# A change to a kernel

A Trainium2 kernel in raw Bass for eight cores. Each change is traced through the code before it is run; then its result is given, and at the end why.

## The inputs

From the reference program:

~~~python
kernel_name = 'mk_macaron_d1_jaxref_1024_676659'
def setup_inputs(seed: int = 0):
    np.random.seed(seed)
    _w = jnp.asarray
    def _L0_attn_setup():
        import jax, jax.numpy as jnp
        import numpy as np
        D_MODEL = 1024
        N_HEADS = 16
        HEAD_DIM = D_MODEL // N_HEADS
        WINDOW = 64
        HALF = WINDOW // 2
        CHUNK = WINDOW
        B, S = (4, 4096)
        key = jax.random.key(seed)
        ks = jax.random.split(key, 6)
        s = 0.02
        D = D_MODEL
        return {'x': jax.random.normal(ks[0], (B, S, D), jnp.float32), 'Wq': jax.random.normal(ks[1], (D, D), jnp.float32) * s, 'bq': jnp.zeros((D,), jnp.float32), 'Wk': jax.random.normal(ks[2], (D, D), jnp.float32) * s, 'bk': jnp.zeros((D,), jnp.float32), 'Wv': jax.random.normal(ks[3], (D, D), jnp.float32) * s, 'bv': jnp.zeros((D,), jnp.float32), 'Wo': jax.random.normal(ks[4], (D, D), jnp.float32) * s, 'bo': jnp.zeros((D,), jnp.float32)}
    _L0_attn_in = _L0_attn_setup()
    def _L0_ffn_setup():
        import jax, jax.numpy as jnp
        import numpy as np
        B, L, D = (2, 2048, 1024)
        E = 15
        H = D * 1
        K = 3
        T = 1.0
        key = jax.random.key(seed)
        ks = jax.random.split(key, 12)
        s = 0.02
        return {'x': jax.random.normal(ks[0], (B, L, D), dtype=jnp.float32), 'router_W': jax.random.normal(ks[1], (D, E), dtype=jnp.float32) * s, 'router_b': jnp.zeros((E,), dtype=jnp.float32), 'sW1': jax.random.normal(ks[2], (D, H), dtype=jnp.float32) * s, 'sb1': jnp.zeros((H,), dtype=jnp.float32), 'sW2': jax.random.normal(ks[3], (H, D), dtype=jnp.float32) * s, 'sb2': jnp.zeros((D,), dtype=jnp.float32), 'eW1': jax.random.normal(ks[4], (E, D, H), dtype=jnp.float32) * s, 'eb1': jnp.zeros((E, H), dtype=jnp.float32), 'eW2': jax.random.normal(ks[5], (E, H, D), dtype=jnp.float32) * s, 'eb2': jnp.zeros((E, D), dtype=jnp.float32)}
    _L0_ffn_in = _L0_ffn_setup()
    _d = {
        "L0_attn_x": _L0_attn_in["x"],
        "L0_attn_Wq": _L0_attn_in["Wq"],
        "L0_attn_bq": _L0_attn_in["bq"],
        "L0_attn_Wk": _L0_attn_in["Wk"],
        "L0_attn_bk": _L0_attn_in["bk"],
        "L0_attn_Wv": _L0_attn_in["Wv"],
        "L0_attn_bv": _L0_attn_in["bv"],
        "L0_attn_Wo": _L0_attn_in["Wo"],
        "L0_attn_bo": _L0_attn_in["bo"],
        "L0_ffn_router_W": _L0_ffn_in["router_W"],
        "L0_ffn_router_b": _L0_ffn_in["router_b"],
        "L0_ffn_sW1": _L0_ffn_in["sW1"],
        "L0_ffn_sb1": _L0_ffn_in["sb1"],
        "L0_ffn_sW2": _L0_ffn_in["sW2"],
        "L0_ffn_sb2": _L0_ffn_in["sb2"],
        "L0_ffn_eW1": _L0_ffn_in["eW1"],
        "L0_ffn_eb1": _L0_ffn_in["eb1"],
        "L0_ffn_eW2": _L0_ffn_in["eW2"],
        "L0_ffn_eb2": _L0_ffn_in["eb2"],
    }
    _x0 = _d["L0_attn_x"]
    _d["L0_attn_x"] = jax.random.normal(jax.random.fold_in(jax.random.key(seed), 1), (1, 16384, 1024), dtype=_x0.dtype)
    del _x0
    return _d
~~~

## The kernel

This version passes the check below. Parts that the changes do not touch are left out, as marked.

~~~python
import numpy as np
from contextlib import ExitStack
import concourse.bass as bass
import concourse.mybir as mybir
from concourse.bass_utils import run_bass_kernel_spmd
F32 = mybir.dt.float32
BF16 = mybir.dt.bfloat16
I32 = mybir.dt.int32
U32 = mybir.dt.uint32
AF = mybir.ActivationFunctionType
ALU = mybir.AluOpType
AX = mybir.AxisListType
P = 128
D = 1024
DC = 8
TOWN = 2048
HALO = 32
TX = TOWN + 2 * HALO
NE = 15
NH = 16
HD = 64
# ... lines 22 to 25 left out
SEQ = 16384
FAR = 1048576.0
CAP1, CAP3 = 512, 640
# ... lines 29 to 35 stand in the diff
class Sig:
    def __init__(self, es, nc, name, book):
        self.h = es.enter_context(nc.semaphore(name))
        self.n = 0
        self.book = book.setdefault(name, {})
    def up(self, key, by=1):
        self.n += by
        self.book[key] = self.n
        return self.h, by
# ... lines 45 to 48 left out
    def again(self, by=1):
        return self.h, by
    def at(self, key):
        return self.h, self.book.get(key, 1)
# ... lines 53 to 57 left out
    def at(self, off, shape, dt):
        self.k += 1
        return self.nc.alloc_sbuf_tensor_at(f"m{self.k}", shape, dt, offset=off).ap()
    def take(self, shape, dt):
        sz = 1
        for d in shape[1:]:
            sz *= d
        sz *= 2 if dt == BF16 else 4
        o = self.off
        self.off = (o + sz + 31) // 32 * 32
        return self.at(o, shape, dt)
def emit(nc, book):
# ... lines 70 to 91 left out
    zd3 = nc.dram_tensor("zd3", [TOWN + 1, D], BF16).ap()
    wb = nc.dram_tensor("wb", [NE + 1, 2, P, DC * D], BF16).ap()
    Yd1 = nc.dram_tensor("Yd1", [NB1 * P, D], F32).ap()
    Yd3 = nc.dram_tensor("Yd3", [NB3 * P, D], F32).ap()
    es = ExitStack()
    with es:
        def sig(name):
            return Sig(es, nc, name, book)
        A0 = 16512
        mem = Mem(nc, A0)
        R = mem.take([P, 17, D], F32)
# ... lines 103 to 105 left out
        zT = mem.take([P, DC, TX], BF16)
        XB0 = mem.off
        xb = [mem.take([P, D], BF16) for _ in range(4)]
# ... lines 109 to 111 left out
        H = mem.take([P, DC, 512], BF16)
        YS0 = mem.off
        Ys = [mem.take([P, D], F32) for _ in range(2)]
# ... lines 115 to 127 left out
        idx = mem.take([P, NBX], U32)
        flag = mem.take([P, 1], I32)
# ... lines 130 to 135 stand in the diff
        basE = mem.take([P, NE], F32)
        den = mem.take([P, 17], F32)
# ... lines 138 to 141 left out
        XB5 = R[:, 16, 0:512].bitcast(BF16)
        XT5 = R[:, 16, 512:1024].bitcast(BF16).rearrange("p (c t) -> p c t", t=P)
# ... lines 144 to 179 left out
        bank = [es.enter_context(nc.psum_tensor(f"bk{i}", [P, 512], F32)).ap() for i in range(8)]
        bankh = [b.bitcast(BF16) for b in bank]
# ... lines 182 to 189 left out
        swst = [sig(f"shared_w_written{m}") for m in range(2)]
        mvr = sig("ln_var_ready")
# ... lines 192 to 200 stand in the diff
        pfx = sig("prefix_ready")
        posd = sig("pos_done")
# ... lines 203 to 205 left out
        idr = sig("idx_ready")
# ... lines 207 to 211 left out
        gx = [sig(f"rows_gathered{i}") for i in range(5)]
        yst = [sig(f"y_stored{i}") for i in range(2)]
# ... lines 214 to 253 left out
        def load_wb(sy, tag):
            u = units[tag]
            _, e, m = tag
            if e == "s":
                sy.wait_ge(*swst[m - 1].at("end"))
                e = NE
            else:
                sy.wait_ge(*cvt[e].at("end"))
            if u - 4 in last_user:
                s, key = last_user[u - 4]
                sy.wait_ge(*s.at(key))
            sy.dma_start(ring[:, u % 4].rearrange("p c n -> p (c n)"), wb[e, m - 1]
                         ).then_inc(*wh[u % 4].up(u, 16))
        def keep_shared(sy, m):
            u = units[("p1", "s", m)]
            sy.wait_ge(*wl[u % 4].at(u))
            sy.dma_start(wb[NE, m - 1], ring[:, u % 4].rearrange("p c n -> p (c n)")
                         ).then_inc(*swst[m - 1].up("end", 16))
        def issue_w(g, tag, src):
# ... lines 273 to 276 left out
                s, key = last_user[u - 4]
                g.wait_ge(*s.at(key))
# ... lines 279 to 284 stand in the diff
                return 512 * g, w
            sh = (ps, "s")
            ge = early[-1]
            last_user[units[sh + (1,)]] = (m1d, (ps, "s", ge, 7))
            last_user[units[sh + (2,)]] = (m2d, (ps, "s", ge, len(groups[ge]) - 1, 1))
            lastsub = {}
            for i, (r, b0, nb) in enumerate(subs):
# ... lines 292 to 296 left out
            tseq, hseq, yseq = {}, {}, {}
            seq = []
            ng = len(groups)
            pieces = []
            for g in early:
                pieces += [("s1", g, dh) for dh in range(8)]
                pieces += [("s2", g, b, n) for b in range(len(groups[g])) for n in range(2)]
            def piece(turned):
                if pieces and groups[pieces[0][1]][-1] <= turned:
                    seq.append(pieces.pop(0))
# ... lines 307 to 318 stand in the diff
            for r in range(NRA):
                seq.append(("ra", r))
                piece(nch)
            seq.append(("pos", 0))
            piece(nch)
            for r in range(NRB):
                seq.append(("rb", r))
                piece(nch)
# ... lines 327 to 359 left out
            xg = xb + [XB5]
# ... lines 361 to 394 left out
            for i in range(nsub):
                for b in range(subs[i][2]):
# ... lines 397 to 403 left out
            ybank = bank[4:7]
            def flat(t):
# ... lines 406 to 415 stand in the diff
                    n = hseq[("m1", i, dh)]
                    if n >= 2:
                        pe.wait_ge(*hr.at((ps, n - 2)))
                    for c in range(DC):
                        mm = pe.matmul(bank[2 + n % 2][:, 0:w], wt[:, c, dh * P:(dh + 1) * P],
                                       XT[:, c, 0:w] if subs[i][2] == 4 else XT5[:, c, :],
                                       start=(c == 0), stop=(c == DC - 1))
                    mm.then_inc(*(m1d.again() if again else m1d.up((ps, i, dh))))
            def mm2(pe, i, blocks, again=False):
                wt = wslot((ps, subs[i][0], 2))
# ... lines 426 to 428 left out
                for b in blocks:
                    for n in range(2):
# ... lines 431 to 433 left out
                        for c in range(DC):
                            mm = pe.matmul(ybank[q % 3], H[:, c, b * P:b * P + P],
                                           wt[:, c, 512 * n:512 * n + 512],
                                           start=(c == 0), stop=(c == DC - 1))
                        mm.then_inc(*(m2d.again() if again else m2d.up((ps, i, b, n))))
            def pe_prog(pe):
                cnt = pe.alloc_register(f"rows_of_expert_{ps}")
                for it in seq:
                    k = it[0]
                    if k == "t":
                        j = it[1]
                        n = tseq[it]
                        if j == 0 and load_x:
# ... lines 447 to 461 stand in the diff
                        mm.then_inc(*lgd.up((ps, j)))
                    elif k == "pos":
# ... lines 464 to 467 left out
                    elif k == "ivp":
# ... lines 469 to 472 left out
                        for q in range(TOPK):
                            mm = pe.matmul(invb, Ab[j % 2][:, q, :],
                                           Bb[j % 2][:, q].rearrange("p a b -> p (a b)"),
                                           start=(j == 0 and q == 0), stop=(j == nch - 1 and q == TOPK - 1))
                        mm.then_inc(*abd.up((ps, j)))
                    elif k == "s1":
                        _, g, dh = it
                        n = hseq[it]
# ... lines 481 to 487 stand in the diff
                        wt = wslot(sh + (1,))
                        for c in range(DC):
                            mm = pe.matmul(bank[2 + n % 2][:, 0:w], wt[:, c, dh * P:(dh + 1) * P],
                                           zT[:, c, c0:c0 + w], start=(c == 0), stop=(c == DC - 1))
                        mm.then_inc(*m1d.up((ps, "s", g, dh)))
                    elif k == "m1":
                        i = it[1]
                        r, _, nb = subs[i]
                        if not split:
                            mm1(pe, i, nb)
                        elif nb == 4:
                            if i == 0:
                                pe.wait_ge(*idr.at(ps))
                            pe.reg_load(cnt, nint[0:1, r:r + 1])
                            with pe.If_lt(cnt, 3 * P + 1):
                                mm1(pe, i, 3)
# ... lines 504 to 510 stand in the diff
                                mm1(pe, i, 1, True)
                    elif k == "s2":
                        _, g, b, n = it
                        q = yseq[it]
                        w = cn[groups[g][b]]
# ... lines 516 to 521 left out
                        for c in range(DC):
                            mm = pe.matmul(ybank[q % 3][0:w, :], H[:, c, b * P:b * P + w],
                                           wt[:, c, 512 * n:512 * n + 512], start=(c == 0), stop=(c == DC - 1))
                        mm.then_inc(*m2d.up((ps, "s", g, b, n)))
                    elif k == "m2":
                        _, i, b = it
                        if not split or (subs[i][2] == 4 and b < 3):
                            mm2(pe, i, [b])
                        else:
                            with pe.If_lt(cnt, (3 * P if subs[i][2] == 4 else 4 * P) + 1):
                                skipped(pe).then_inc(*m2d.up_all([(ps, i, b, n) for n in range(2)]))
                            with pe.Else():
                                mm2(pe, i, [b], True)
                    elif k == "gt":
                        _, i, b = it
                        n = tseq[it]
# ... lines 538 to 544 stand in the diff
                        mm.then_inc(*tdn.up((ps, n)))
                    elif k == "bt":
                        j = it[1]
# ... lines 548 to 558 stand in the diff
                                pe.wait_ge(*yev.at((ps, q - 3)))
                            pe.matmul(ybank[q % 3][0:cn[j], :], cwT[:, j % 2, 0:cn[j]],
                                      biasT[0:16, 512 * h2:512 * h2 + 512],
                                      start=True, stop=True).then_inc(*m2d.up((ps, "bi", j, h2)))
            def relu1(s, i, again=False):
                w = P * subs[i][2]
                for dh in range(8):
                    n = hseq[("m1", i, dh)]
                    s.wait_ge(*m1d.at((ps, i, dh)))
                    s.activation(H[:, dh, 0:w], bank[2 + n % 2][:, 0:w], AF.Relu,
                                 bias=eb1c[:, dh, subs[i][0]:subs[i][0] + 1]
                                 ).then_inc(*(hr.again() if again else hr.up((ps, n))))
            def act_prog(s):
                cnt = s.alloc_register(f"rows_of_expert_act_{ps}")
                if load_x:
                    for g in range(4):
                        s.dma_start(R[:, 4 * g:4 * g + 4, :],
                                    x[512 * g:512 * g + 512, :].rearrange("(j p) d -> p j d", p=P)
                                    ).then_inc(*xs[g].up("x", 16))
                    s.dma_start(R[0:2 * HALO, 16, :], x[TOWN:TX, :]).then_inc(*xs[4].up("x", 16))
                for it in seq:
                    k = it[0]
                    if k == "st":
# ... lines 582 to 602 stand in the diff
                        pt = bankh[n % 2].rearrange("p (c t) -> p c t", t=P)
                        s.copy(zT[:, :, j * P:j * P + cn[j]], pt[:, :, 0:cn[j]]).then_inc(*tev.up((ps, n)))
# ... lines 605 to 608 left out
                    elif k == "s1":
# ... lines 610 to 613 left out
                        s.activation(H[:, dh, 0:w], bank[2 + n % 2][:, 0:w], AF.Relu,
                                     bias=sb1c[:, dh:dh + 1]).then_inc(*hr.up((ps, n)))
                    elif k == "m1":
# ... lines 617 to 621 left out
                        else:
                            with s.If_lt(cnt, 4 * P + 1):
                                s.wait_ge(*m1d.at((ps, i, 7)))
                                s.nop().then_inc(*hr.up_all([(ps, hseq[("m1", i, dh)]) for dh in range(8)]))
                            with s.Else():
                                relu1(s, i, True)
                    elif k == "gt":
                        _, i, b = it
                        n = tseq[it]
                        s.wait_ge(*tdn.at((ps, n)))
                        if i == 0:
                            s.wait_ge(*idr.at(ps))
                        pt = bankh[n % 2].rearrange("p (c t) -> p c t", t=P)
                        s.copy(xt(i, b), pt).then_inc(*tev.up((ps, n)))
                    elif k == "bt":
                        j = it[1]
                        n = tseq[("bi", j)]
                        s.wait_ge(*tdn.at((ps, n)))
                        if j >= 2:
                            s.wait_ge(*m2d.at((ps, "bi", j - 2, 1)))
                        s.copy(cwT[:, j % 2, :], bankh[n % 2][0:16, 0:P]).then_inc(*tev.up((ps, n)))
            def dve_prog(v):
                def bce(t):
                    return t.unsqueeze(2).broadcast_to((P, nch, NE))
                if load_x:
# ... lines 647 to 662 left out
                    v.nop().then_inc(*cs.up("split"))
                for it in seq:
                    k = it[0]
                    if k == "st":
# ... lines 667 to 691 stand in the diff
                        for j in range(nch):
                            v.wait_ge(*lgd.at((ps, j)))
# ... lines 694 to 704 left out
                    elif k == "ra" and it[1] == 1:
# ... lines 706 to 713 left out
                        v.nop().then_inc(*lga.up(ps))
# ... lines 715 to 728 left out
                    elif k == "ra" and it[1] == 3:
# ... lines 730 to 747 left out
                        v.nop().then_inc(*pfx.up(ps))
# ... lines 749 to 760 left out
                    elif k == "rb" and it[1] == 0:
# ... lines 762 to 778 left out
                        v.nop().then_inc(*posr.up(ps))
# ... lines 780 to 804 left out
                    elif k == "ivd":
# ... lines 806 to 821 left out
                        v.nop().then_inc(*abr.up((ps, j)))
                    elif k == "idx":
# ... lines 824 to 830 left out
                        v.nop().then_inc(*idr.up(ps))
                    elif k == "cw":
# ... lines 833 to 845 left out
                        v.nop().then_inc(*cwr.up(ps))
# ... lines 847 to 855 left out
                    elif k == "m2":
                        _, i, b = it
                        yb = ybn[(i, b)]
                        if yb >= 2:
                            v.wait_ge(*yst[yb % 2].at((ps, yb - 2)))
# ... lines 861 to 874 left out
            def sp_prog(sy):
                if load_x:
                    sy.dma_start(Ys[1][0:1, :], bv).then_inc(*ldh.up("bv", 16))
                    sy.dma_start(Ys[1][1:2, :], bo).then_inc(*ldh.up("bo", 16))
                    sy.dma_start(cf, cft).then_inc(*ldh.up("cf", 16))
                    sy.dma_start(colc, colb).then_inc(*ldh.up("colc", 16))
                    sy.dma_start(rbb, rbias.partition_broadcast(P)).then_inc(*ldh.up("rbb", 16))
                    sy.dma_start(eb1c, eb1.rearrange("p (c e) -> p c e", e=NE)).then_inc(*ldh.up("end", 16))
                    sy.wait_ge(*cs.at("split"))
                    hz = Ys[0][0:1, 0:512].bitcast(BF16)
                    sy.dma_start(zd1[0:1, :], hz).then_inc(*ld2.up("z1", 16))
                    sy.dma_start(zd3[0:1, :], hz).then_inc(*ld2.up("z3", 16))
                    for row, home in ((0, 64), (1, 32)):
                        for q in range(3):
                            sy.dma_start(biasT[home + q:home + q + 1, :],
                                         XT[row:row + 1, 2 * q:2 * q + 2, :].rearrange("p a b -> p (a b)")
                                         ).then_inc(*ld2.up("end", 16))
# ... lines 892 to 898 stand in the diff
                    for r, m in ((0, 2), (1, 1), (1, 2)):
                        load_wb(sy, (ps, r, m))
                for i in range(nsub):
                    r, b0 = subs[i][0:2]
                    if not load_x and lastsub[r] == i and r + 2 <= NE and r + 2 not in DIRECT:
                        load_wb(sy, (ps, r + 2, 1) if r + 2 < NE else ("t", "s", 1))
                    for b in range(subs[i][2]):
                        yb = ybn[(i, b)]
                        sy.wait_ge(*yev.at((ps, yseq[("m2", i, b, 1)])))
                        sy.dma_start(Yd[P * (b0 + b):P * (b0 + b + 1), :],
                                     Ys[yb % 2]).then_inc(*yst[yb % 2].up((ps, yb), 16))
                    if not load_x and lastsub[r] == i and r + 2 <= NE and r + 2 not in DIRECT:
                        load_wb(sy, (ps, r + 2, 2) if r + 2 < NE else ("t", "s", 2))
# ... lines 912 to 931 stand in the diff
                    g.dma_start(maskb, masks).then_inc(*ld.up("mask", 16))
                    g.dma_start(biasT[0:NE, :], eb2).then_inc(*ld.up("eb2", 16))
                    g.dma_start(biasT[NE:NE + 1, :], sb2).then_inc(*ld.up("end", 16))
                for n, (tag, W) in enumerate(first_w):
# ... lines 936 to 941 stand in the diff
                gather(0)
                if load_x:
# ... lines 944 to 947 left out
                for i in range(nsub):
                    r = subs[i][0]
                    first, last = i == 0 or subs[i - 1][0] != r, lastsub[r] == i
                    if first and r + 1 < NE and (load_x or r + 1 in DIRECT):
# ... lines 952 to 966 left out
            with nc.If(fv > 0):
                with nc.Block(no_gpsimd_drain=True) as blk:
# ... lines 969 to 980 left out
                    def _(pe):
                        n = q = 0
                        for e in range(NE):
                            pe.wait_ge(*fbw.at((ps, e)))
                            for gi in range(ng):
                                c0, w = gcols(gi)
                                for dh in range(8):
                                    if n >= 2:
                                        pe.wait_ge(*fbh.at((ps, n - 2)))
                                    for c in range(DC):
                                        mm = pe.matmul(bank[2 + n % 2][:, 0:w],
                                                       ring[:, 2, c, dh * P:(dh + 1) * P],
                                                       zT[:, c, c0:c0 + w], start=(c == 0), stop=(c == DC - 1))
                                    mm.then_inc(*fbm1.up((ps, n)))
                                    n += 1
                                pe.wait_ge(*fbh.at((ps, n - 1)))
                                for b, j in enumerate(groups[gi]):
                                    for h2 in range(2):
                                        if q >= 3:
                                            pe.wait_ge(*fbr.at((ps, q - 3)))
                                        for c in range(DC):
                                            mm = pe.matmul(ybank[q % 3][0:cn[j], :], H[:, c, b * P:b * P + cn[j]],
                                                           ring[:, 3, c, 512 * h2:512 * h2 + 512], start=(c == 0), stop=(c == DC - 1))
                                        mm.then_inc(*fbm2.up((ps, e, j, h2)))
                                        q += 1
                    @blk.scalar
                    def _(s):
                        n = 0
                        for e in range(NE):
                            for gi in range(ng):
                                w = gcols(gi)[1]
                                for dh in range(8):
                                    s.wait_ge(*fbm1.at((ps, n)))
                                    s.activation(H[:, dh, 0:w], bank[2 + n % 2][:, 0:w], AF.Relu,
                                                 bias=eb1c[:, dh, e:e + 1]).then_inc(*fbh.up((ps, n)))
# ... lines 1016 to 1030 left out
        def attention(first_w, next_wb):
# ... lines 1032 to 1114 left out
            cvs = [("cv", e, m, c) for e in CONV_A for m in range(2) for c in (0, 2, 4, 6)]
            for s in range(8):
# ... lines 1117 to 1123 stand in the diff
                        b = 2 * s + 4 + i // 2
                        if b <= 15 or (b == 16):
                            fa += vitem(b)[i % 2:i % 2 + 1]
                    else:
                        if s + 2 <= 8:
                            fb += kitem(s + 2)[2 * (i - 4):2 * (i - 4) + 2]
# ... lines 1130 to 1141 stand in the diff
                        js = (2 * s + 8, 2 * s + 9)
                        if i < 6:
# ... lines 1144 to 1189 left out
            def pe_prog(pe):
                for it in seq:
                    k = it[0]
                    if k == "t2":
# ... lines 1194 to 1197 left out
                        for c in range(DC):
                            mm = pe.transpose(bk[:, c, 0:w], zs[j % 2][0:w, c * P:(c + 1) * P], ident[0:w, 0:w])
                        mm.then_inc(*fld.up(it))
                    elif k in ("K", "Q"):
# ... lines 1202 to 1209 left out
                        for c in range(DC):
                            mm = pe.matmul(bk[:, 0:w], wt[:, c, do * P:(do + 1) * P],
                                           zTg[g % 2][:, c, c0:c0 + w], start=(c == 0), stop=(c == DC - 1))
                        mm.then_inc(*fld.up(it))
# ... lines 1214 to 1238 left out
                    elif k == "sc":
# ... lines 1240 to 1263 left out
                        mm.then_inc(*scd.up(u))
                    elif k == "tr":
# ... lines 1266 to 1274 left out
                        mm.then_inc(*ptd.up(u))
                    elif k == "av":
# ... lines 1277 to 1284 left out
                        for part in range(2):
                            kn = P if part == 0 else 64
                            for e in (0, 2, 1, 3):
                                h = 4 * hq + e // 2 + 2 * (e % 2)
                                r0 = HD * (h % 2)
                                mm = pe.matmul(pc[r0:r0 + HD, e % 2, :],
# ... lines 1291 to 1293 left out
                        mm.then_inc(*avd.up(u))
            def act_prog(s):
                for it in seq:
                    k = it[0]
                    if k == "s2a":
# ... lines 1299 to 1302 left out
                        s.activation(rstd[0:w, a:b], mv[0:w, a:b, 1], AF.Sqrt,
                                     bias=epsc[0:w, :]).then_inc(*sdr.up(("a", js)))
                    elif k == "z2":
                        j = it[1]
                        w = P if j < 16 else 64
                        s.wait_ge(*nrr.at(("a", j)))
# ... lines 1309 to 1311 left out
                        s.activation(zs[j % 2][0:w, :], R[0:w, j, :], AF.Identity, bias=nmr[0:w, j:j + 1],
                                     scale=rstd[0:w, j:j + 1]).then_inc(*zr.up(("a", j)))
# ... lines 1314 to 1339 left out
                    elif k == "K":
# ... lines 1341 to 1345 left out
                        s.activation(KT[g % 3][:, do, 0:w], bank[6 + fseq[it] % 2][:, 0:w], AF.Identity,
                                     bias=bkc[:, do:do + 1]).then_inc(*fla.up(it))
                    elif k == "Q":
# ... lines 1349 to 1352 left out
                        s.activation(QT[g % 2][:, do, :], bank[6 + fseq[it] % 2][:, 0:256], AF.Identity,
                                     bias=bqc[:, do:do + 1], scale=0.125).then_inc(*fla.up(it))
# ... lines 1355 to 1366 left out
                    elif k == "tr":
# ... lines 1368 to 1371 left out
                        pt = bankh[4].rearrange("p (a h t) -> p a h t", a=2, t=P)
                        s.copy(PT[u % 2][:, 0], pt[:, 0])
                        s.copy(PT[u % 2][0:64, 1], pt[0:64, 1]).then_inc(*ptr.up(u))
# ... lines 1375 to 1383 left out
            def dve_prog(v):
                for it in seq:
                    k = it[0]
                    if k == "ca":
# ... lines 1388 to 1394 left out
                        v.nop().then_inc(*cmb.up(("a", (j, q))))
                    elif k == "s2a":
# ... lines 1397 to 1399 left out
                        for n, j in enumerate(js):
                            v.bn_stats(st6[0:w, n, 0, :], R[0:w, j, 0:512])
                            v.bn_stats(st6[0:w, n, 1, :], R[0:w, j, 512:1024])
                        v.drain()
                        for n, j in enumerate(js):
# ... lines 1405 to 1410 stand in the diff
                        a, b = js[0], js[-1] + 1
                        v.wait_ge(*sdr.at(("a", js)))
                        v.reciprocal(rstd[0:w, a:b], rstd[0:w, a:b])
                        v.drain()
                        v.scalar_tensor_tensor(out=nmr[0:w, a:b], in0=mv[0:w, a:b, 0], scalar=-1.0,
                                               in1=rstd[0:w, a:b],
                                               op0=ALU.mult, op1=ALU.mult)
                        v.drain()
                        ins = v.nop()
                        for j in js[:1]:
                            ins.then_inc(*nrr.up(("a", j)))
# ... lines 1422 to 1437 left out
                    elif k == "sc":
# ... lines 1439 to 1442 left out
                        for half in range(2):
                            ins = v.tensor_reduce(out=nmx[u % 2][:, 2 * half:2 * half + 2],
                                                  in_=sbk(u)[half][:, 0:384].rearrange("p (a b) -> p a b", b=192),
                                                  axis=AX.X, op=ALU.max, negate=True)
# ... lines 1447 to 1451 left out
            def pool_prog(g):
                for it in seq:
# ... lines 1454 to 1458 left out
                    elif k == "cg":
# ... lines 1460 to 1467 left out
                        g.indirect_dma_start(Yg[bf][0:w, :], None, Yd1, bass.IndirectOffsetOnAxis(
                            ap=Sc[0:w, q, j:j + 1], axis=0)).then_inc(*gy[bf].up(("a", (j, q)), 16))
# ... lines 1470 to 1484 left out
        def tail(groups, late):
# ... lines 1486 to 1517 left out
            def pe_prog(pe):
                for it in seq:
                    if it[0] == "sm1":
                        g = it[1]
                        for dh in range(8):
# ... lines 1523 to 1531 left out
                            mm.then_inc(*m1d.up(("t", n)))
                    elif it[0] == "sm2":
                        g = it[1]
                        pe.wait_ge(*hr.at(("t", hs[(g, 7)])))
                        for b in range(4):
                            for n in range(2):
# ... lines 1538 to 1547 left out
                                mm.then_inc(*m2d.up(("t", q)))
            def act_prog(s):
                for it in seq:
                    if it[0] == "sm1":
                        g = it[1]
                        for dh in range(8):
                            n = hs[(g, dh)]
                            s.wait_ge(*m1d.at(("t", n)))
                            s.activation(H[:, dh, :], bank[2 + n % 2], AF.Relu,
                                         bias=sb1c[:, dh:dh + 1]).then_inc(*hr.up(("t", n)))
            def dve_prog(v):
                for it in seq:
                    if it[0] == "c":
                        j = it[1]
                        for q in range(TOPK):
# ... lines 1563 to 1567 left out
                            v.nop().then_inc(*cmb.up(("t", n)))
# ... lines 1569 to 1623 left out
        groups, _ = ffn("p3", 16, [0, 1], CAP3, zd3, Yd3, NB3, subs3, False,
                        [], CONV_3, [], True)
        tail(groups, [2, 3])
def build_program():
    book = {}
# ... lines 1629 to 1706 left out
    return np.ascontiguousarray(np.concatenate(parts, axis=0)).reshape(1, SEQ, D).astype(np.float32)
~~~

## The check

Each version is built for the chip and then run in the instruction-level simulator with its race detector on. The run must end, and the outputs must be finite and agree with the reference within bounds. A version can fail by a data race, a semaphore race, a deadlock, NaN or inf, wrong values, a read of memory that it has not written, or a refusal by the build. The simulator fills memory that was never written with NaN and refuses most reads of bytes that still belong to an earlier tile.

## Change 1, to the kernel above

~~~diff
--- before.py
+++ after.py
@@ -29,7 +29,8 @@
 NB1, NB3 = NE * CAP1 // P, NE * CAP3 // P
 NBX = 80
 NRA, NRB, RA_EXP = 5, 3, 1
-CONV_1, CONV_A, CONV_3, DIRECT = (12, 13), (0, 1, 2, 3, 5, 6, 7, 8), (10, 11), (4, 9, 14)
+ST_A = 14
+CONV_1, CONV_A, CONV_3, DIRECT = (12, 13), (0, 1, 2, 3, 5, 6, 7, 9), (10,), (4, 8, 11, 14)
 C_ID, C_UP, C_IO, C_ON = 0, 128, 256, 384
 F_IO, F_VAL, F_INV, F_PIX, F_EPS = 0, 15, 32, 49, 50
 NCF = 52
@@ -130,6 +131,7 @@
         nint = mem.take([P, NE], I32)
         st6 = mem.take([P, 4, 2, 6], F32)
         mv = mem.take([P, 17, 2], F32)
+        mv3 = mem.take([P, 17, 2], F32)
         rstd = mem.take([P, 17], F32)
         nmr = mem.take([P, 17], F32)
         nbc = mem.take([P, NE], F32)
@@ -192,9 +194,10 @@
         sdr = sig("ln_std_ready")
         nrr = sig("ln_scale_ready")
         zr = sig("z_ready")
-        zst = [sig(f"z_stored{i}") for i in range(4)]
+        zst = [sig(f"z_stored{i}") for i in range(6)]
         tdn = sig("transposed")
         tev = sig("transposed_out")
+        tevd = sig("transposed_out_dve")
         lgd = sig("logits_done")
         lga = sig("logits_less_max")
         lge = sig("logits_exp")
@@ -279,6 +282,9 @@
             g.dma_start(ring[:, u % 4], src.rearrange("(c p) n -> p c n", p=P)).then_inc(*wl[u % 4].up(u, 16))
         def ffn(ps, nch, early, cap, zd, Yd, nblk, subs, load_x, first_w, converted, next_w, split):
             groups = [list(range(4 * q, min(4 * q + 4, nch))) for q in range((nch + 3) // 4)]
+            zb = xb if load_x else xb + [XB5, XT5.rearrange("p c t -> p (c t)")]
+            nz = len(zb)
+            mvp = mv if load_x else mv3
             cn = [P if j < 16 else 2 * HALO for j in range(17)]
             def gcols(g):
                 w = sum(cn[j] for j in groups[g])
@@ -307,12 +313,15 @@
             seq.append(("st", 0))
             seq.append(("z", 0))
             for j in range(nch):
-                if j % 4 == 2 and j // 4 + 1 < ng:
+                if load_x and j % 4 == 2 and j // 4 + 1 < ng:
                     seq.append(("st", j // 4 + 1))
+                if not load_x and j == 0:
+                    seq.append(("st", ng - 1))
                 if j + 1 < nch:
                     seq.append(("z", j + 1))
                 seq.append(("t", j))
-                piece(j - 1)
+                if load_x:
+                    piece(j - 1)
                 if j >= 1:
                     seq.append(("lg", j - 1))
             seq.append(("lg", nch - 1))
@@ -406,10 +415,16 @@
                 return t[:, 0:nch, :].rearrange("p a b -> p (a b)")
             def skipped(pe):
                 return pe.matmul(bank[7][0:16, 0:16], ident[:, 0:16], ident[:, 0:16], start=True, stop=True)
+            def st_chunks(g):
+                if load_x:
+                    return groups[g][0], groups[g][-1] + 1
+                return (0, 12) if g == 0 else (12, 16)
+            def turned(n):
+                return (tevd if not load_x and n < nch else tev).at((ps, n))
             def mm1(pe, i, nb, again=False):
                 w = P * nb
                 for b in range(subs[i][2]):
-                    pe.wait_ge(*tev.at((ps, tseq[("gt", i, b)])))
+                    pe.wait_ge(*turned(tseq[("gt", i, b)]))
                 pe_need_w(pe, (ps, subs[i][0], 1))
                 wt = wslot((ps, subs[i][0], 1))
                 for dh in range(8):
@@ -447,15 +462,15 @@
                             pe.wait_ge(*ld.at("end"))
                         pe.wait_ge(*zr.at((ps, j)))
                         if n >= 2:
-                            pe.wait_ge(*tev.at((ps, n - 2)))
+                            pe.wait_ge(*turned(n - 2))
                         pt = bankh[n % 2].rearrange("p (c t) -> p c t", t=P)
                         for c in range(DC):
-                            mm = pe.transpose(pt[:, c, 0:cn[j]], xb[j % 4][0:cn[j], c * P:(c + 1) * P],
+                            mm = pe.transpose(pt[:, c, 0:cn[j]], zb[j % nz][0:cn[j], c * P:(c + 1) * P],
                                               ident[0:cn[j], 0:cn[j]])
                         mm.then_inc(*tdn.up((ps, n)))
                     elif k == "lg":
                         j = it[1]
-                        pe.wait_ge(*tev.at((ps, tseq[("t", j)])))
+                        pe.wait_ge(*turned(tseq[("t", j)]))
                         for c in range(DC):
                             mm = pe.matmul(lgb[0:cn[j], j, :], zT[:, c, j * P:j * P + cn[j]], rWb[:, c, :],
                                            start=(c == 0), stop=(c == DC - 1))
@@ -481,7 +496,7 @@
                         c0, w = gcols(g)
                         if dh == 0:
                             for j in groups[g]:
-                                pe.wait_ge(*tev.at((ps, tseq[("t", j)])))
+                                pe.wait_ge(*turned(tseq[("t", j)]))
                             pe_need_w(pe, sh + (1,))
                         if n >= 2:
                             pe.wait_ge(*hr.at((ps, n - 2)))
@@ -504,7 +519,7 @@
                             with pe.Else():
                                 mm1(pe, i, 4, True)
                         else:
-                            pe.wait_ge(*tev.at((ps, tseq[("gt", i, 0)])))
+                            pe.wait_ge(*turned(tseq[("gt", i, 0)]))
                             with pe.If_lt(cnt, 4 * P + 1):
                                 skipped(pe).then_inc(*m1d.up_all([(ps, i, dh) for dh in range(8)]))
                             with pe.Else():
@@ -538,7 +553,7 @@
                         h = home(i, b)
                         pe.wait_ge(*gx[h].at((ps, i)))
                         if n >= 2:
-                            pe.wait_ge(*tev.at((ps, n - 2)))
+                            pe.wait_ge(*turned(n - 2))
                         pt = bankh[n % 2].rearrange("p (c t) -> p c t", t=P)
                         for c in range(DC):
                             mm = pe.transpose(pt[:, c, :], xg[h][:, c * P:(c + 1) * P], ident)
@@ -548,11 +563,11 @@
                         n = tseq[("bi", j)]
                         pe.wait_ge(*cwr.at(ps))
                         if n >= 2:
-                            pe.wait_ge(*tev.at((ps, n - 2)))
+                            pe.wait_ge(*turned(n - 2))
                         pe.transpose(bankh[n % 2][0:16, 0:P], cwb[:, j, :], ident).then_inc(*tdn.up((ps, n)))
                     elif k == "bi":
                         j = it[1]
-                        pe.wait_ge(*tev.at((ps, tseq[it])))
+                        pe.wait_ge(*turned(tseq[it]))
                         for h2 in range(2):
                             q = yseq[("bi", j, h2)]
                             if q >= 3:
@@ -582,21 +597,21 @@
                         g = it[1]
                         if g == 0 and load_x:
                             s.wait_ge(*ldh.at("end"))
-                        a, b = groups[g][0], groups[g][-1] + 1
+                        a, b = st_chunks(g)
                         s.wait_ge(*mvr.at((ps, g)))
                         w = cn[a]
-                        s.activation(rstd[0:w, a:b], mv[0:w, a:b, 1], AF.Sqrt,
+                        s.activation(rstd[0:w, a:b], mvp[0:w, a:b, 1], AF.Sqrt,
                                      bias=epsc[0:w, :]).then_inc(*sdr.up((ps, g)))
                     elif k == "z":
                         j = it[1]
                         s.wait_ge(*nrr.at((ps, j // 4)))
-                        if j >= 4:
-                            s.wait_ge(*tdn.at((ps, tseq[("t", j - 4)])))
-                            s.wait_ge(*zst[j % 4].at((ps, j - 4)))
+                        if j >= nz:
+                            s.wait_ge(*tdn.at((ps, tseq[("t", j - nz)])))
+                            s.wait_ge(*zst[j % nz].at((ps, j - nz)))
                         w = cn[j]
-                        s.activation(xb[j % 4][0:w, :], R[0:w, j, :], AF.Identity, bias=nmr[0:w, j:j + 1],
+                        s.activation(zb[j % nz][0:w, :], R[0:w, j, :], AF.Identity, bias=nmr[0:w, j:j + 1],
                                      scale=rstd[0:w, j:j + 1]).then_inc(*zr.up((ps, j)))
-                    elif k == "t":
+                    elif k == "t" and load_x:
                         j = it[1]
                         n = tseq[it]
                         s.wait_ge(*tdn.at((ps, n)))
@@ -667,25 +682,35 @@
                         g = it[1]
                         if load_x:
                             v.wait_ge(*xs[g].at("x"))
-                        for n, j in enumerate(groups[g]):
+                        todo = [j for j in groups[g] if load_x or j >= ST_A]
+                        for n, j in enumerate(todo):
                             w = cn[j]
                             v.bn_stats(st6[0:w, n, 0, :], R[0:w, j, 0:512])
                             v.bn_stats(st6[0:w, n, 1, :], R[0:w, j, 512:1024])
                         v.drain()
-                        for n, j in enumerate(groups[g]):
+                        for n, j in enumerate(todo):
                             w = cn[j]
-                            v.bn_aggr(mv[0:w, j, :], st6[0:w, n].rearrange("p a b -> p (a b)"))
+                            v.bn_aggr(mvp[0:w, j, :], st6[0:w, n].rearrange("p a b -> p (a b)"))
                         v.drain()
                         v.nop().then_inc(*mvr.up((ps, g)))
-                        a, b = groups[g][0], groups[g][-1] + 1
+                        a, b = st_chunks(g)
+                        w = cn[a]
                         v.wait_ge(*sdr.at((ps, g)))
                         v.reciprocal(rstd[0:w, a:b], rstd[0:w, a:b])
                         v.drain()
-                        v.scalar_tensor_tensor(out=nmr[0:w, a:b], in0=mv[0:w, a:b, 0], scalar=-1.0,
+                        v.scalar_tensor_tensor(out=nmr[0:w, a:b], in0=mvp[0:w, a:b, 0], scalar=-1.0,
                                                in1=rstd[0:w, a:b],
                                                op0=ALU.mult, op1=ALU.mult)
                         v.drain()
                         v.nop().then_inc(*nrr.up((ps, g)))
+                        for h in range(g + 1, (b + 3) // 4):
+                            nrr.book[(ps, h)] = nrr.n
+                    elif k == "t" and not load_x:
+                        j = it[1]
+                        n = tseq[it]
+                        v.wait_ge(*tdn.at((ps, n)))
+                        pt = bankh[n % 2].rearrange("p (c t) -> p c t", t=P)
+                        v.tensor_copy(zT[:, :, j * P:j * P + P], pt).then_inc(*tevd.up((ps, n)))
                     elif k == "ra" and it[1] == 0:
                         if load_x:
                             v.wait_ge(*ld2.at("end"))
@@ -892,7 +917,7 @@
                 for j in range(nch):
                     sy.wait_ge(*zr.at((ps, j)))
                     sy.dma_start(zd[P * j + 1:P * j + 1 + cn[j], :],
-                                 xb[j % 4][0:cn[j], :]).then_inc(*zst[j % 4].up((ps, j), 16))
+                                 zb[j % nz][0:cn[j], :]).then_inc(*zst[j % nz].up((ps, j), 16))
                     if load_x and j in (9, 13):
                         keep_shared(sy, 1 + (j > 9))
                 if not load_x:
@@ -912,20 +937,31 @@
                 for yb in (len(ybn) - 2, len(ybn) - 1):
                     sy.wait_ge(*yst[yb % 2].at((ps, yb)))
             def pool_prog(g):
+                cnt = g.alloc_register(f"rows_of_expert_pool_{ps}")
                 def gather(i):
                     r, b0, nb = subs[i]
                     if i == 0:
                         g.wait_ge(*idr.at(ps))
-                        for j in range(nch - 4, nch):
-                            g.wait_ge(*zst[j % 4].at((ps, j)))
+                        for j in range(nch - nz, nch):
+                            g.wait_ge(*zst[j % nz].at((ps, j)))
                             g.wait_ge(*tdn.at((ps, tseq[("t", j)])))
+                    if split:
+                        g.reg_load(cnt, nint[0:1, r:r + 1])
                     for b in range(nb):
                         h = home(i, b)
                         before = [q for q in range(i) if subs[q][2] == nb]
                         if before:
                             g.wait_ge(*tdn.at((ps, tseq[("gt", before[-1], b)])))
-                        g.indirect_dma_start(xg[h], None, zd, bass.IndirectOffsetOnAxis(
-                            ap=idx[:, b0 + b:b0 + b + 1], axis=0)).then_inc(*gx[h].up((ps, i), 16))
+                        if split and (nb == 1 or b == 3):
+                            with g.If_lt(cnt, (4 * P if nb == 1 else 3 * P) + 1):
+                                g.indirect_dma_start(xg[h][0:16, :], None, zd, bass.IndirectOffsetOnAxis(
+                                    ap=idx[0:16, b0 + b:b0 + b + 1], axis=0)).then_inc(*gx[h].up((ps, i), 16))
+                            with g.Else():
+                                g.indirect_dma_start(xg[h], None, zd, bass.IndirectOffsetOnAxis(
+                                    ap=idx[:, b0 + b:b0 + b + 1], axis=0)).then_inc(*gx[h].again(16))
+                        else:
+                            g.indirect_dma_start(xg[h], None, zd, bass.IndirectOffsetOnAxis(
+                                ap=idx[:, b0 + b:b0 + b + 1], axis=0)).then_inc(*gx[h].up((ps, i), 16))
                 if load_x:
                     g.dma_start(cb, cbt).then_inc(*ld.up("cb", 16))
                     g.dma_start(rWb, rW.rearrange("(c p) e -> p c e", p=P)).then_inc(*ld.up("rW", 16))
@@ -936,6 +972,9 @@
                     if load_x:
                         g.wait_ge(*xs[(0, 2, 4, 4)[n]].at("x"))
                     issue_w(g, tag, W)
+                if not load_x:
+                    for j in range(nch - nz, nch):
+                        g.wait_ge(*zst[j % nz].at((ps, j)))
                 for e in converted:
                     for m in range(2):
                         convert(g, e, m, 0, DC)
@@ -1117,7 +1156,7 @@
                 for i in range(8):
                     u = 8 * s + i
                     seq.append(cvs.pop(0))
-                    fa, fb = [], []
+                    fa, fb, fc = [], [], []
                     if i < 4:
                         if s + 1 < 8:
                             fb += qitem(s + 1)[2 * i:2 * i + 2]
@@ -1130,12 +1169,15 @@
                         if s >= 1:
                             b = 2 * (s - 1) + (i - 4) // 2
                             fa += [("O", b, (i - 4) % 2)]
+                            if i % 2 and b < ST_A:
+                                fc += [("s3", b)]
                     seq.append(("sc", u))
                     seq += fa
                     seq.append(("nm", u))
                     if u >= 1:
                         seq.append(("tr", u - 1))
                     seq += fb
+                    seq += fc
                     if u >= 2:
                         seq.append(("av", u - 2))
                     if s + 4 < 8:
@@ -1405,6 +1447,13 @@
                             v.bn_aggr(mv[0:w, j, :], st6[0:w, n].rearrange("p a b -> p (a b)"))
                         v.drain()
                         v.nop().then_inc(*mvr.up(("a", js)))
+                    elif k == "s3":
+                        j = it[1]
+                        v.drain()
+                        v.bn_stats(st6[:, 3, 0, :], R[:, j, 0:512])
+                        v.bn_stats(st6[:, 3, 1, :], R[:, j, 512:1024])
+                        v.drain()
+                        v.bn_aggr(mv3[:, j, :], st6[:, 3].rearrange("p a b -> p (a b)"))
                     elif k == "s2b":
                         js = it[1]
                         w = P if js[0] < 16 else 64
~~~

### Trace

**Step 1. The diff, in order.**
- Expert sets: `CONV_A` takes 9 for 8, `CONV_3` is (10,), `DIRECT` is (4, 8, 11, 14); `ST_A = 14`.
- New tile `mv3`; `zst` grows to 6; new semaphore `tevd`.
- `zb`, `nz`, `mvp`: in p3 six z buffers, the extra two being `XB5` and `XT5` inside `R[:, 16]`.
- Order in p3: only st 0 and st 3, and no `piece(j - 1)` in the z loop.
- `st_chunks`, `turned`: new helpers; PE waits go through `turned`.
- ACT: `mvp`, `zb`, `nz`; "t" only in p1. DVE: partial statistics, aliases in `nrr.book`, and the p3 copy of "t".
- SP stores from `zb`. Pool: register `cnt`, conditional 16-row gathers, waits on `zst` before conversions.
- Attention: "s3" items write `mv3` through `st6[:, 3]`.

**Step 2. Expert sets.** `CONV_1` (12, 13), `CONV_A` with eight, `CONV_3` (10) and `DIRECT` (4, 8, 11, 14) make 15, each expert once. `cvs` has 8·2·4 = 64 items and the attention loop pops 8·8 = 64. On SP, at the last sub of r = 2, 6, 9 and 12, r + 2 is 4, 8, 11 and 14, so the load is skipped. On Pool, `r + 1 in DIRECT` holds at the first sub of 3, 7, 10 and 13. The slots are those of expert r − 1, whose last use does not wait on this load. Expert 10 is converted before `gather(0)`, and SP loads it at r = 8. The body of `pe_need_w` is left out. No hole in the cover.

**Step 3. Space.** `mv3` takes 17·2·4 = 136 bytes, rounded to 160. It stands beside `mv`, which attention already uses. The total cannot be formed; growth is small.

**Step 4. Are the statistics of all 16 chunks written before st reads them?** In attention, s = 1..7 with i = 5 and 7 gives b = 2(s−1) + (i−4)//2: s = 1 gives 0 and 1, s = 4 gives 6 and 7, s = 7 gives 12 and 13. `b < ST_A` keeps all 14. In p3, st 0 has `todo` = [], and st 3 has [14, 15]. The square roots read `mv3` over (0, 12) and (12, 16). Every entry read has a writer named `mv3`.

**Step 5. Does "s3" see the finished R[:, b]?** The item is appended after ("O", b, 1), with ("O", b, 0) one unit earlier. The handler of "O" is left out. Adding a PSUM product to R takes an engine with two tensor inputs and PSUM access; the Trainium skill says GpSimd has no PSUM access. VectorE is the natural place, and there `v.drain()` precedes `bn_stats`. No printed line puts the write elsewhere. `st6[:, 3]` is guarded by the leading drain against an older `bn_aggr`, and by the middle drain between write and read. The printed `js` pairs use n = 0 and 1, so the unguarded end of "s3" meets no later write of slot 3 except behind another drain.

**Step 6. Order of st, z, and nrr keys.** Sequence: st 0, z 0, st 3, z 1, t 0, z 2, t 1, lg 0. DVE st 0 posts `mvr`, ACT takes the root, DVE posts `nrr`; `range(1, (12 + 3)//4)` names keys 1 and 2 with the same count. st 3 posts key 3; `range(4, 4)` is empty. z 0, z 5 and z 11 wait on the first count, z 12 on the second. ACT reaches st 3 after z 0, which waits on st 0 only. There is no cycle.

**Step 7. Six z buffers.** z 0..5 start with no wait; `XB5` and `XT5` occupy different halves of `R[:, 16]`, and p3 has nch = 16, so no z reads chunk 16. z 6 waits on `tdn` of t 0 and on `zst[0]` for store 0; z 11 on t 5 and `zst[5]`; z 15 on t 9 and `zst[3]`. All stand earlier in the sequence or on SP, whose loop only waits on `zr`. `XT5` flattens to 1024 bf16, matching `XB5`. One store per semaphore is in flight at a time, so 16 identifies it.

**Step 8. When are those buffers reused?** `gather(0)` waits on `zst` and `tdn` for j = 10..15, covering slots 4, 5, 0, 1, 2, 3. The first one-block sub gathers into `XB5` later on Pool. ACT writes `XT5` for that sub only after `tdn` of its transpose, which needs `gx`, which is issued after those waits. The reuse is ordered through the gather.

**Step 9. The move of "t" to DVE.** t items take n = 0..15, since gt and bi come later in the sequence. `turned(n)` gives `tevd` for n < 16 and `tev` for the rest. Transpose 16 waits on `turned(14)` from DVE; 18 waits on `turned(16)` from ACT. t 2 writes bank 0 after DVE's copy of t 0, while DVE may read bank 1: no shared bank. lg j and s1 wait on `turned`, so zT is written before it is read. The copy has one PSUM bf16 input and a bf16 SBUF output, which the Trainium skill's PSUM page permits for VectorE reads. Any left-out wait still on `tev` for n < 16 cannot be judged.

**Step 10. Removed pieces.** `early` = [0, 1] gives 32 pieces. The old loop issued 12, for j = 4..15; the ra, pos and rb lines can issue 9 now. The other 23 depend on left-out sequence lines. Their order among themselves is unchanged, and PE, ACT and DVE walk the same list, so delay alone forms no cycle.

**Step 11. Conditional gathers.** Pool has waited on `idr`, the same signal that PE uses before its `reg_load` of `nint`. With cnt ≤ 384, block 3 brings 16 rows; with cnt ≤ 512, the one-block sub brings 16. Does PE read unwritten rows? The transpose takes all 128 rows of `xg[h]`; rows 16..127 hold finite z data: slot 3 from z 15, `XB5` from z 10, all 128 partitions, or an earlier gather. Are those stale columns used? `mm1(pe, i, 3)` runs under the same bound 3·P + 1 and reads columns 0..383; the one-block sub skips under 4·P + 1. At 385 or 513 both sides take the full branch. Each branch adds 16 to `gx[h]`, counted once by `up` and repeated by `again`. WAR on `xg[h]` stays under the `tdn` wait above the branch.

**Step 12. Pool's new wait before conversions.** It needs stores 10..15, from SP, from ACT's z. None needs cvt 10 or a gather. SP's `load_wb` follows its store loop. It ends.

**Step 13. Weighing.** No fault was found in the printed lines. The riskiest new access is the transpose of a partly gathered `XB5`; z 10 wrote all its rows, and the matching `If_lt` bounds keep stale columns out of the result. What remains open is left-out code: the engine of "O", the draining of pieces, and any unconverted `tev` wait. The forecast is a pass.

Verdict before the run: it passes the check (chance of passing: 83 in 100).

### Result

The version passed the check. It also gave the right result on a Trainium2 chip.

## Why change 1 passed

A near version deadlocked:

~~~text
DeadlockException: Deadlock detected!
simulate(): machine quiescent with 5 timeline(s) still parked — deadlock:
  Core 0: PE waits for ACT, ACT waits for PE.
  The program has branches, so an instruction said to be still to come may never run.
  Core 0: PE is stuck at I-25344 (EventSemaphore, just before kernel.py:472): transposed_out (Sem145) is 96 and must be >= 186. ACT I-32113 (TensorCopy, kernel.py:647) would add 1, but comes 68 instructions after I-32045, where ACT is stuck; 104 more instructions would add to it.
[cut]
~~~

From that version to this one (the hunks that bear on the fault; 7 others are left out):

~~~diff
--- before.py
+++ after.py
@@ -198,4 +198,5 @@
         tdn = sig("transposed")
         tev = sig("transposed_out")
+        tevd = sig("transposed_out_dve")
         lgd = sig("logits_done")
         lga = sig("logits_less_max")
@@ -419,8 +420,10 @@
                     return groups[g][0], groups[g][-1] + 1
                 return (0, 12) if g == 0 else (12, 16)
+            def turned(n):
+                return (tevd if not load_x and n < nch else tev).at((ps, n))
             def mm1(pe, i, nb, again=False):
                 w = P * nb
                 for b in range(subs[i][2]):
-                    pe.wait_ge(*tev.at((ps, tseq[("gt", i, b)])))
+                    pe.wait_ge(*turned(tseq[("gt", i, b)]))
                 pe_need_w(pe, (ps, subs[i][0], 1))
                 wt = wslot((ps, subs[i][0], 1))
@@ -460,5 +463,5 @@
                         pe.wait_ge(*zr.at((ps, j)))
                         if n >= 2:
-                            pe.wait_ge(*tev.at((ps, n - 2)))
+                            pe.wait_ge(*turned(n - 2))
                         pt = bankh[n % 2].rearrange("p (c t) -> p c t", t=P)
                         for c in range(DC):
@@ -468,5 +471,5 @@
                     elif k == "lg":
                         j = it[1]
-                        pe.wait_ge(*tev.at((ps, tseq[("t", j)])))
+                        pe.wait_ge(*turned(tseq[("t", j)]))
                         for c in range(DC):
                             mm = pe.matmul(lgb[0:cn[j], j, :], zT[:, c, j * P:j * P + cn[j]], rWb[:, c, :],
@@ -708,5 +711,5 @@
                         v.wait_ge(*tdn.at((ps, n)))
                         pt = bankh[n % 2].rearrange("p (c t) -> p c t", t=P)
-                        v.tensor_copy(zT[:, :, j * P:j * P + P], pt).then_inc(*tev.up((ps, n)))
+                        v.tensor_copy(zT[:, :, j * P:j * P + P], pt).then_inc(*tevd.up((ps, n)))
                     elif k == "ra" and it[1] == 0:
                         if load_x:
~~~

The fragile place is moving the p3 copy of "t" from ACT to DVE. `Sig.up` does `self.n += by` and stores that count under the key, so counts follow the order in which programs are emitted, not the order in which engines run. With one `tev` incremented by both engines, every ACT copy written earlier pushes up the count of DVE's copies. This rule comes from the code.

The near version's DVE copy used `tev.up((ps, n))`. PE stopped just before the "lg" matmul: `transposed_out` was 96 and had to reach 186. The numbers fit: p1 gives 17 + 60 + 17 = 94, p3's ACT copies 75 + 16 = 91, so DVE's first copy is number 186. The value 96 is 94 plus DVE's copies of t 0 and t 1. Those copies had thus run, yet lg 0 was told to wait for 90 more increments. With PE stopped there, DVE gets no further transpose to copy, so 90 of ACT's 91 later copies would have to supply them, and those wait on PE. The outstanding 105 (1 + 104) equals 201 − 96. The split into t, gt and bt is likely, since some sequence lines are left out.

Here DVE increments `tevd`, and `turned(n)` picks `tevd` for `not load_x and n < nch`, else `tev`. Each semaphore has one incrementing engine in p3, so its counts match that engine's order.

The trace in hindsight. The forecast was right, and step 9 decided it: it checked that `turned` splits at n = 16. It did not see why one shared semaphore would fail, and step 13 ranked the partly gathered `XB5` above it.

Step 7 is false in "z 0..5 start with no wait": `s.wait_ge(*nrr.at((ps, j // 4)))` stands before every z. Those six skip the `tdn` and `zst` waits.

Step 10's "delay alone forms no cycle" was a guess about left-out sequence lines. Step 5 guessed that VectorE handles "O". Step 8 assumed where `home` and `xt` point. The result settles for the simulated run the doubts on unconverted `tev` waits, piece draining and "O"; the chip also gave the right result.

To carry over. When a copy moves to another engine in a kernel whose semaphore targets are numbered at emission, check whether its old semaphore still has increments from the first engine, and recount the first wait's target against what can have run by then.
